# A change to a kernel

A Trainium2 kernel in raw Bass. Each change is traced through the code before it is run; then its result is given, and at the end why.

## The inputs

From the reference program:

~~~python
kernel_name = 'mk_early_fusion_d1_tok_img2048_r4_1f2298'
~~~

The reference program's inputs, by name, type and shape:

~~~text
x: float32 [8, 256, 64, 2]
txt: float32 [8, 128, 512]
L0_tok_log_dt: float32 [256]
L0_tok_log_w_real: float32 [256, 64]
L0_tok_w_imag: float32 [256, 64]
L0_attn_W_to_kv: float32 [128, 512]
L0_attn_W_compress: float32 [64, 128]
L0_attn_ln_gamma: float32 [64]
L0_attn_ln_beta: float32 [64]
L0_attn_W_q_comp: float32 [64, 64]
L0_attn_W_kv_comp: float32 [128, 64]
L0_attn_W_comp2lat: float32 [128, 64]
L0_attn_W_out_res: float32 [512, 128]
L0_attn_b_out_res: float32 [512]
L0_ffn_gate_weight: float32 [8, 512]
L0_ffn_gate_w: float32 [8, 352, 512]
L0_ffn_up_w: float32 [8, 352, 512]
L0_ffn_down_w: float32 [8, 512, 352]
L0_ffn_sh_gate_w: float32 [704, 512]
L0_ffn_sh_up_w: float32 [704, 512]
L0_ffn_sh_down_w: float32 [512, 704]
~~~

## The kernel

This version passes the check below. Parts that the changes do not touch are left out, as marked.

~~~python
from contextlib import ExitStack
import concourse.bass as bass
import numpy as np
from concourse import mybir
F32 = mybir.dt.float32
I32 = mybir.dt.int32
U32 = mybir.dt.uint32
F16 = mybir.dt.float16
ALU = mybir.AluOpType
ACT = mybir.ActivationFunctionType
AX = mybir.AxisListType
P = 128
B, H, N, D = 8, 256, 64, 512
TXT = 128
S = H + TXT
# ... lines 16 to 18 left out
DC = 64
DL = 128
E, EG = 8, 4
F = 352
KC = D // P
FCH = [(0, P), (P, P), (2 * P, F - 2 * P)]
BLK = 2 * KC * F + len(FCH) * D
# ... lines 26 to 29 left out
PW, AW = 64, 8
# ... lines 31 to 33 left out
SCALE = DC**-0.5
# ... lines 35 to 45 left out
class Steps:
    def __init__(self, sem, names, looped=False):
        self.sem, self.names, self.looped, self.done = sem, list(names), looped, 0
        assert len(set(self.names)) == len(self.names)
    def at(self, name, i=0):
        n = self.names.index(name) + 1
        if not self.looped:
            return n
        return (i + 1) * len(self.names) + n
    def last(self, i=0):
        return self.done if not self.looped else (i + 1) * len(self.names) + self.done
    def turn(self):
        self.done = 0
    def now(self, name):
        assert self.names[self.done % len(self.names)] == name, (name, self.names[self.done % len(self.names)])
        self.done += 1
        return self.sem
def columns(items):
    cols, at = {}, 0
# ... lines 65 to 76 left out
PAR, NPAR = columns([
    ("to_kv", D), ("compress_T", DC), ("out_res_T", D), ("lat_2", 2 * DC), ("q", P), ("q_rot", P), ("k", P),
# ... lines 79 to 100 left out
def rope_table():
    dim = np.arange(0, DC, 2, dtype=np.float32) / np.float32(DC)
# ... lines 103 to 122 left out
def build(nc, a):
    with ExitStack() as ctx:
# ... lines 125 to 128 left out
        def steps(name, names, looped=False):
            return Steps(sem(name), names, looped)
        big = sb("big", [P, NB * BLK])
        work = sb("work", [P, WORK])
        early = sb("early", [P, NEARLY])
        late = sb("late", [P, NLATE])
        gate_T = sb("gate_T", [P, KC * E])
        PS = ctx.enter_context(nc.psum_tensor("PS", [P, 8, 512], F32))
        def cut(tile, at, *dims):
            n = int(np.prod(dims))
            v = tile[:, at:at + n]
            if len(dims) == 1:
                return v
            names = "abcd"[:len(dims)]
            return v.rearrange(f"p ({' '.join(names)}) -> p {' '.join(names)}", **dict(zip(names, dims)))
        def ec(name):
            return early[:, EARLY[name][0]:EARLY[name][1]]
        def lc(name):
            return late[:, LATE[name][0]:LATE[name][1]]
        ident = lc("ident")
        HT0 = NB * BLK - NT * D
        htok = cut(big, HT0, NT, D)
        Q = H * AW
        Y = cut(big, 0, B * AW, P)
        U, V, ZR, ZI, KR = (cut(big, 4 * Q + k * Q, Q) for k in range(5))
        T = [cut(big, HT0 + k * Q, Q) for k in range(2)]
        G1 = [cut(big, HT0 + (2 + k) * Q, Q) for k in range(2)]
        G2 = [cut(big, HT0 + (4 + k) * Q, Q) for k in range(2)]
        SA = [cut(work, k * H, H) for k in range(16)]
        MAG = [cut(work, 16 * H + k * Q, Q) for k in range(2)]
        POW = [cut(big, 4 * Q + 5 * Q + NPAR + NROPE + k * Q, Q) for k in range(2)]
        assert 4 * Q + 5 * Q + NPAR + NROPE + 2 * Q <= HT0
        CR, CI, TZ, GR, GI, MZ = T[0], T[1], G1[0], G1[1], G2[0], G2[1]
        A1, A2, B1, B2 = (cut(big, k * Q, Q) for k in range(4))
        assert Q == HC * PW
        s_early, s_dt, s_w, s_c, s_late, s_txt = (sem(n) for n in ("s_early", "s_dt", "s_w", "s_c", "s_late", "s_txt"))
        s_store = sem("s_store")
        set_v = steps("set_v", [
            "xk", "xk2", "xf", "xf2", "xnum", "xden", "xrec", "xe", "xbits", "x", "rho", "s", "k", "k2", "s1", "s2", "s3", "r", "r2", "kz", "kz2", "rz", "den", "rden", "em", "sh2",
            "emsh", "t2", "er", "t3", "ei", "im2", "p1", "p2", "p3", "Dr", "p4", "p5", "p6", "Di", "al0", "al1",
            "be0", "be1", "A1", "A2", "U", "kI", "gI", "cI", "kR", "gR", "cR", "ZR", "ZI"])
# ... lines 170 to 176 stand in the diff
        tr_p = steps("tr_p", [f"bank{k}" for k in range(2 * B)])
        tr_v = steps("tr_v", [f"bank{k}" for k in range(0, 2 * B, 2)])
        tr_a = steps("tr_a", [f"bank{k}" for k in range(1, 2 * B, 2)])
        DT, EW, WI, RHO, S_, R, KS, RZ, SH, CH, TH, X1, X2, X3, X4, X5 = SA
        AL, BE = SH, CH
        XX, XK, XF, XTH = (cut(work, k * H, 2 * H) for k in (0, 4, 6, 8))
        def tok_sync(sp):
            sp.dma_start(cut(work, 0, 2 * H), a["dt_w"]).then_inc(s_dt, 16)
            sp.dma_start(WI, a["w_imag"]).then_inc(s_w, 16)
            sp.dma_start(early[:], a["early"]).then_inc(s_early, 16)
            sp.dma_start(CR, a["c_real"]).then_inc(s_c, 16)
            sp.dma_start(CI, a["c_imag"]).then_inc(s_c, 16)
            sp.dma_start(late[:], a["late"]).then_inc(s_late, 16)
            attn_sync(sp)
            sp.wait_ge(tok_p.sem, tok_p.at("mm1b", TURNS - 1))
            sp.dma_start(htok[:, 2::3, :], a["txt"]).then_inc(s_txt, 16)
        def tok_scalar(act):
            act.wait_ge(set_v.sem, set_v.at("xf2"))
            act.activation(XTH, XF, ACT.Tanh, scale=0.5).then_inc(set_a.now("xt"), 1)
            act.wait_ge(set_v.sem, set_v.at("rho"))
            act.activation(TH, RHO, ACT.Tanh, scale=0.5).then_inc(set_a.now("th"), 1)
            act.wait_ge(set_v.sem, set_v.at("r2"))
            act.wait_ge(s_early, 16)
            act.activation(SH, R, ACT.Sin, scale=SIN_PI).then_inc(set_a.now("sh"), 1)
            act.activation(CH, R, ACT.Sin, scale=SIN_PI, bias=ec("half_pi_low")).then_inc(set_a.now("ch"), 1)
            act.wait_ge(set_g.sem, set_g.at("mz"))
            act.activation(MZ, MZ, ACT.Exp).then_inc(set_a.now("mz"), 1)
            act.wait_ge(set_v.sem, set_v.at("cI"))
            act.activation(GI, GI, ACT.Sin, scale=-TWO_PI).then_inc(set_a.now("sinI"), 1)
# ... lines 206 to 225 stand in the diff
        def tr_out(k):
            c, a0 = k // 2, (k % 2) * 4
            return htok[:, 3 * c:3 * c + 2, a0 * PW:(a0 + 4) * PW].rearrange("p t (a b) -> p t a b", b=PW)
        def tr_in(k):
            return PS[:, 4 + k % 4, :].rearrange("p (a t b) -> p t a b", a=4, t=2)
        def over_b(x):
            return x.unsqueeze(2).broadcast_to([P, HC, PW])
        def tok_gpsimd(pool):
            pool.wait_ge(set_v.sem, set_v.at("x"))
            pool.tensor_tensor(X4, EW, EW, ALU.mult).then_inc(set_g.now("a2"), 1)
            pool.wait_ge(s_w, 16)
            pool.tensor_tensor(X5, WI, WI, ALU.mult).then_inc(set_g.now("b2"), 1)
            pool.wait_ge(set_g.sem, set_g.at("b2"))
            pool.tensor_tensor(X4, X4, X5, ALU.add).then_inc(set_g.now("m2"), 1)
            pool.wait_ge(set_v.sem, set_v.at("rho"))
            pool.wait_ge(s_early, 16)
            pool.tensor_tensor(
                MZ.rearrange("p (h a) -> p h a", a=AW), RHO.unsqueeze(2).broadcast_to([P, H, AW]),
                ec("iota_a").unsqueeze(1).broadcast_to([P, H, AW]), ALU.mult).then_inc(set_g.now("mz"), 1)
            pool.wait_ge(set_v.sem, set_v.at("rz"))
            pool.tensor_tensor(
                TZ.rearrange("p (h a) -> p h a", a=AW), RZ.unsqueeze(2).broadcast_to([P, H, AW]),
                ec("iota_al").unsqueeze(1).broadcast_to([P, H, AW]), ALU.mult).then_inc(set_g.now("tz"), 1)
            pool.wait_ge(set_v.sem, set_v.at("be1"))
            pool.wait_ge(s_c, 32)
            pool.tensor_tensor(hc(B1), hc(CR), BE.unsqueeze(2).broadcast_to([P, H, B]), ALU.mult).then_inc(set_g.now("B1"), 1)
            pool.tensor_tensor(hc(B2), hc(CI), AL.unsqueeze(2).broadcast_to([P, H, B]), ALU.mult).then_inc(set_g.now("B2"), 1)
            pool.wait_ge(set_g.sem, set_g.at("B2"))
            pool.tensor_tensor(V, B1, B2, ALU.subtract).then_inc(set_g.now("V"), 1)
            pool.sem_inc(tok_g.sem, len(tok_g.names))
            pool.wait_ge(set_v.sem, set_v.at("ZI"))
            pool.wait_ge(set_g.sem, set_g.at("V"))
            with pool.Fori(0, TURNS) as i:
                pool.wait_ge(tok_v.sem, tok_v.at("P1", i - 1))
                pool.tensor_tensor(
                    T[1].rearrange("p (h b) -> p h b", b=PW), over_b(R[:, bass.ds(i * 64 + HC, HC)]),
                    ec("iota_b").unsqueeze(1).broadcast_to([P, HC, PW]), ALU.mult).then_inc(tok_g.now("t1"), 1)
                for u in range(2):
                    pool.wait_ge(tok_v.sem, tok_v.at(f"P{u}", i - 1))
                    pool.tensor_tensor(
                        MAG[u].rearrange("p (h b) -> p h b", b=PW), over_b(RHO[:, bass.ds(i * 64 + u * 32, HC)]),
                        ec("iota_b").unsqueeze(1).broadcast_to([P, HC, PW]), ALU.mult).then_inc(tok_g.now(f"rb{u}"), 1)
                for u in range(2):
                    pool.wait_ge(tok_p.sem, tok_p.at(f"mm{u}b", i - 1))
# ... lines 270 to 275 left out
        def chunk_c(x, i, u):
            return hc(x)[:, bass.ds(i * 64 + u * 32, HC), :].unsqueeze(3).broadcast_to([P, HC, B, AW])
        def chunk_a(x, i, u):
            return x.rearrange("p (h a) -> p h a", a=AW)[:, bass.ds(i * 64 + u * 32, HC), :].unsqueeze(2).broadcast_to(
                [P, HC, B, AW])
        def tok_vector(dve):
# ... lines 282 to 392 left out
            own()
            v.tensor_tensor(ZR, MZ, GR, ALU.mult).then_inc(set_v.now("ZR"), 1)
            own()
            v.tensor_tensor(ZI, MZ, GI, ALU.mult).then_inc(set_v.now("ZI"), 1)
            dve.sem_inc(tok_v.sem, len(tok_v.names))
            own()
            dve.wait_ge(set_g.sem, set_g.at("V"))
            with dve.Fori(0, TURNS) as i:
                for u in range(2):
                    if u == 0:
                        dve.wait_ge(tok_v.sem, tok_v.at("P0", i - 1))
                        v.tensor_tensor(
                            T[0].rearrange("p (h b) -> p h b", b=PW), over_b(R[:, bass.ds(i * 64, HC)]),
                            ec("iota_b").unsqueeze(1).broadcast_to([P, HC, PW]), ALU.mult).then_inc(tok_v.now("t0"), 1)
                        dve.wait_ge(tok_v.sem, tok_v.at("t0", i))
                    else:
                        dve.wait_ge(tok_g.sem, tok_g.at("t1", i))
                        dve.wait_ge(tok_v.sem, tok_v.at("g0", i))
                    v.tensor_scalar(KR, T[u], ec("phase"), MAGIC, ALU.add, ALU.add).then_inc(tok_v.now(f"k{u}"), 1)
                    dve.wait_ge(tok_v.sem, tok_v.at(f"k{u}", i))
                    v.scalar_tensor_tensor(T[u], KR, MAGIC, T[u], ALU.subtract, ALU.subtract).then_inc(
                        tok_v.now(f"g{u}"), 1)
                    dve.wait_ge(tok_v.sem, tok_v.at(f"g{u}", i))
                    v.tensor_scalar(T[u], T[u], ec("low"), ec("high"), ALU.max, ALU.min).then_inc(tok_v.now(f"ang{u}"), 1)
                for u in range(2):
                    dve.wait_ge(tok_p.sem, tok_p.at(f"mm{u}b", i - 1))
                    v.tensor_tensor(hca(G1[u]), chunk_c(U, i, u), chunk_a(ZR, i, u), ALU.mult).then_inc(
                        tok_v.now(f"G1_{u}"), 1)
                    dve.wait_ge(tok_a.sem, tok_a.at(f"sin{u}", i))
                    v.tensor_tensor(POW[u], MAG[u], T[u], ALU.mult).then_inc(tok_v.now(f"P{u}"), 1)
            dve.wait_ge(s_late, 16)
            for k in range(0, 2 * B, 2):
                dve.wait_ge(tr_p.sem, tr_p.at(f"bank{k}"))
                v.tensor_copy(tr_out(k), tr_in(k)).then_inc(tr_v.now(f"bank{k}"), 1)
        def tok_tensor(pe):
            pe.sem_inc(tok_p.sem, len(tok_p.names))
            with pe.Fori(0, TURNS) as i:
                for u in range(2):
# ... lines 431 to 437 stand in the diff
                                out = PS[HALF * half:HALF * (half + 1), 2 * u + x, hr * 64:(hr + 1) * 64]
                                lhsT = POW[u][:, h * PW:(h + 1) * PW]
                                pe.matmul(out, lhsT, G1[u][:, h * 64:(h + 1) * 64], start=True, stop=False)
# ... lines 441 to 447 stand in the diff
                    pe.wait_ge(t.sem, t.at(f"bank{k - 4}"))
                for x in range(4):
                    mm = pe.transpose(PS[:, 4 + k % 4, x * P:(x + 1) * P], Y[:, 4 * k + x, :], ident)
                mm.then_inc(tr_p.now(f"bank{k}"), 1)
        AT0 = 4 * Q + 5 * Q
        at_next = [AT0]
        def alloc(*dims):
            at = at_next[0]
            at_next[0] += int(np.prod(dims))
            assert at_next[0] <= HT0
            return cut(big, at, *dims)
        par, rope = alloc(NPAR), alloc(NROPE)
        WCC, WSUM, WO = alloc(KC, DC), alloc(D), alloc(D)
        XN = [alloc(D) for _ in range(2)]
        XNT = [alloc(D) for _ in range(2)]
        CN, CH_T, QR, KROT, TQ, TK, VS, OT = alloc(3, 2 * DC), alloc(S), alloc(S), alloc(S), alloc(S), alloc(S), alloc(3, P), alloc(S)
        PR = [alloc(6 * P) for _ in range(2)]
        PT = [alloc(6 * P) for _ in range(2)]
        CSQ = TQ.rearrange("p (a b) -> p a b", a=3)
        st_at = [0]
        def small(*dims):
            at = st_at[0]
            st_at[0] += int(np.prod(dims))
            return cut(work, at, *dims)
        ST, MEAN, RS = small(NT, 6), small(NT), small(NT)
        CSUM, CVAR, CRS, EPS_HALF = small(6), small(6), small(6), small(6)
        NMAX, NMS, SUM, RSUM = small(2, 3), small(2, 3), small(2, 3), small(2, 3)
        def pc(name):
            return par[:, PAR[name][0]:PAR[name][1]]
        def rc(name):
            return rope[:, ROPE[name][0]:ROPE[name][1]]
        P_AT = [0, P, 3 * P]
        T_AT = [0, 3 * P, 5 * P]
        W6 = range(6)
        PAIRS = B // 2
        s_par, s_rope = sem("s_par"), sem("s_rope")
        STAT_STEPS = ["m_sum", "m_mean", "m_dev", "m_dev2", "m_ve", "m_vo", "m_eps"]
        pre_p = steps("pre_p", ["wcc", "wo"])
        pre_v = steps("pre_v", ["wsum", "wcc", "wo"] + [f"st{k}" for k in range(6)] + STAT_STEPS)
        pre_g = steps("pre_g", ["rs", "rs_rest"])
        rest_v = steps("rest_v", [f"st{k}" for k in range(6, NT)] + STAT_STEPS)
        co_v = steps("co_v", [f"x{w}" for w in W6] + ["csum", "cn", "csq", "cvar", "ceps", "chn"], True)
        co_p = steps("co_p", ["T0", "T1"] + [x for w in range(4) for x in (f"C{w}", f"T{w + 2}")] + ["C4", "C5"], True)
        co_a = steps("co_a", [f"xT{w}" for w in W6], True)
        co_g = steps("co_g", [f"hb{w}" for w in W6] + ["crs"], True)
        at_v = steps("at_v", ["q1", "q2", "q", "k1", "k2", "k"]
# ... lines 494 to 496 left out
        at_g = steps("at_g", [f"low{k}" for k in range(PIECES)], True)
        at_a = steps("at_a", ["chT", "vs", "high0", "scaled0", "high1", "scaled1"]
# ... lines 499 to 501 left out
        at_p = steps("at_p", ["ct", "q", "qr", "k", "kr", "v", "sc0", "sc1", "pt0a", "pt0b", "pt1a", "pt1b", "O0", "O1"]
# ... lines 503 to 507 left out
        def attn_tensor(pe):
            pe.wait_ge(s_par, 16)
            for c in range(KC):
                mm = pe.matmul(PS[:, 0, c * DC:(c + 1) * DC], pc("to_kv")[:, c * P:(c + 1) * P], pc("compress_T"),
                               start=True, stop=True)
            mm.then_inc(pre_p.now("wcc"), 1)
# ... lines 514 to 518 left out
            pe.sem_inc(at_p.sem, len(at_p.names))
            pe.sem_inc(co_p.sem, len(co_p.names))
            def x_T(j, w):
                pe.wait_ge(co_v.sem, co_v.at(f"x{w}", j))
                pe.wait_ge(co_a.sem, co_a.at(f"xT{w - 2}", j) if w >= 2 else co_a.at(f"xT{w + 4}", j - 1))
                for c in range(KC):
                    mm = pe.transpose(PS[:, w % 2, c * P:(c + 1) * P], XN[w % 2][:, c * P:(c + 1) * P], ident)
                mm.then_inc(co_p.now(f"T{w}"), 1)
            def compress(j, w):
# ... lines 528 to 531 left out
                for c in range(KC):
                    mm = pe.matmul(PS[:, 2, blk * P + bt * DC:blk * P + (bt + 1) * DC],
                                   XNT[w % 2][:, c * P:(c + 1) * P], WCC[:, c, :], start=(c == 0), stop=(c == KC - 1))
                mm.then_inc(co_p.now(f"C{w}"), 1)
# ... lines 536 to 542 left out
            def turn(i, ahead):
                at_p.turn()
                co_p.turn()
                j = i + 1
                pe.wait_ge(co_v.sem, co_v.at("chn", i))
                for blk in range(3):
                    mm = pe.transpose(PS[:, 3, blk * P:(blk + 1) * P], CN[:, blk, :], ident)
                mm.then_inc(at_p.now("ct"), 1)
                if ahead:
# ... lines 552 to 557 left out
                for blk in range(3):
                    mm = pe.matmul(PS[:, 3, blk * P:(blk + 1) * P], CH_T[:, blk * P:(blk + 1) * P], pc("v"), start=True, stop=True)
                mm.then_inc(at_p.now("v"), 1)
                pe.wait_ge(at_v.sem, at_v.at("k", i))
                for bt in range(2):
                    half = slice(DC * bt, DC * (bt + 1))
                    for tb in range(3):
# ... lines 565 to 567 left out
                        mm = pe.matmul(PS[:, bank, at + tb * P:at + (tb + 1) * P], ident, rc("mask"), start=False, stop=True)
                    mm.then_inc(at_p.now(f"sc{bt}"), 1)
                if ahead:
# ... lines 571 to 573 left out
                for bt in range(2):
                    pe.wait_ge(at_v.sem, at_v.at(f"pn2_{bt}", i))
                    blocks = [(sb, tb) for sb in range(3) for tb in range(sb, 3)]
                    for n, (sb, tb) in enumerate(blocks):
                        at = P_AT[tb] + sb * P
                        mm = pe.transpose(PS[:, 4 + 2 * bt + n // 4, (n % 4) * P:(n % 4 + 1) * P], PR[bt][:, at:at + P], ident)
                        if n == 3:
                            mm.then_inc(at_p.now(f"pt{bt}a"), 1)
                    mm.then_inc(at_p.now(f"pt{bt}b"), 1)
                    if ahead:
                        compress(j, bt + 2)
                        x_T(j, bt + 4)
                for bt in range(2):
# ... lines 587 to 589 left out
                    for sb in range(3):
                        mm = pe.matmul(PS[DC * bt:DC * (bt + 1), 3, sb * P:S], VS[:, sb, DC * bt:DC * (bt + 1)],
                                       PT[bt][:, T_AT[sb]:T_AT[sb] + (3 - sb) * P], start=(sb == 0), stop=(sb == 2))
                    mm.then_inc(at_p.now(f"O{bt}"), 1)
                if ahead:
# ... lines 595 to 597 left out
                for w in W6:
                    bt, tb = w // 3, w % 3
                    half = slice(DC * bt, DC * (bt + 1))
# ... lines 601 to 604 left out
            with pe.Fori(0, PAIRS - 1) as i:
                turn(i, True)
            turn(PAIRS - 1, False)
        def tile(i, w):
            return htok[:, bass.ds(i * 6 + w, 1), :].rearrange("p a d -> p (a d)")
# ... lines 610 to 628 left out
        def attn_vector(dve):
            v = nc.vector
            dve.wait_ge(s_par, 16)
            v.tensor_tensor(WSUM, pc("to_kv"), pc("out_res_T"), ALU.add).then_inc(pre_v.now("wsum"), 1)
            dve.wait_ge(pre_p.sem, pre_p.at("wcc"))
            v.tensor_copy(WCC, PS[:, 0, 0:KC * DC].rearrange("p (a b) -> p a b", a=KC)).then_inc(pre_v.now("wcc"), 1)
            dve.wait_ge(pre_p.sem, pre_p.at("wo"))
            v.tensor_copy(WO, PS[:, 1, :]).then_inc(pre_v.now("wo"), 1)
            dve.wait_ge(s_txt, 16)
            dve.wait_ge(tr_v.sem, tr_v.at(f"bank{2 * B - 2}"))
            dve.wait_ge(tr_a.sem, tr_a.at(f"bank{2 * B - 1}"))
            def first_stats(st, t):
                v.bn_stats(ST[:, t, :], htok[:, t, :]).then_inc(st.now(f"st{t}"), 1)
            for t in W6:
                first_stats(pre_v, t)
            dve.wait_ge(pre_v.sem, pre_v.last())
            moments(dve, pre_v, MEAN, RS, None, slice(0, 6))
            dve.wait_ge(pre_g.sem, pre_g.at("rs"))
            dve.sem_inc(at_v.sem, len(at_v.names))
            dve.sem_inc(co_v.sem, len(co_v.names))
            def norm(j, w):
                dve.wait_ge(co_p.sem, co_p.at(f"T{w - 2}", j) if w >= 2 else co_p.at(f"T{w + 4}", j - 1))
                v.tensor_scalar(XN[w % 2], tile(j, w), MEAN[:, bass.ds(j * 6 + w, 1)], RS[:, bass.ds(j * 6 + w, 1)],
                                ALU.subtract, ALU.mult).then_inc(co_v.now(f"x{w}"), 1)
            def norm_c(j):
                def own():
                    dve.wait_ge(co_v.sem, co_v.last(j))
                dve.wait_ge(co_p.sem, co_p.at("C5", j))
                c6 = PS[:, 2, 0:6 * DC].rearrange("p (g d) -> p g d", d=DC)
                cn6 = CN.rearrange("p a (b d) -> p (a b) d", d=DC)
                sq6 = CSQ.rearrange("p a (b d) -> p (a b) d", d=DC)
                v.tensor_reduce(CSUM, c6, AX.X, ALU.add).then_inc(co_v.now("csum"), 1)
                own()
                dve.wait_ge(at_p.sem, at_p.at("ct", j - 1))
                v.scalar_tensor_tensor(cn6, CSUM.unsqueeze(2).broadcast_to([P, 6, DC]), -1.0 / DC, c6, ALU.mult, ALU.add).then_inc(
                    co_v.now("cn"), 1)
                own()
                dve.wait_ge(at_v.sem, at_v.at("q", j - 1))
                v.tensor_tensor(sq6, cn6, cn6, ALU.mult).then_inc(co_v.now("csq"), 1)
                own()
# ... lines 669 to 674 stand in the diff
                norm(0, w)
                for k in range(3):
                    first_stats(rest_v, 6 + 3 * w + k)
# ... lines 678 to 683 stand in the diff
                co_v.turn()
                j = i + 1
                def own():
                    dve.wait_ge(at_v.sem, at_v.last(i))
                if ahead:
                    norm(j, 0)
                    norm(j, 1)
                for x, bank, out, tmp in (("q", 4, QR, TQ), ("k", 6, KROT, TK)):
                    dve.wait_ge(at_p.sem, at_p.at(x, i))
                    if x == "q":
                        dve.wait_ge(co_v.sem, co_v.at("cvar", i))
                    else:
                        own()
                    v.tensor_tensor(out, PS[:, bank, 0:S], rc("cos"), ALU.mult).then_inc(at_v.now(x + "1"), 1)
                    dve.wait_ge(at_p.sem, at_p.at(x + "r", i))
                    v.tensor_tensor(tmp, PS[:, bank + 1, 0:S], rc("sin"), ALU.mult).then_inc(at_v.now(x + "2"), 1)
                    own()
                    v.tensor_tensor(out, out, tmp, ALU.add).then_inc(at_v.now(x), 1)
                if ahead:
                    norm(j, 2)
                for bt in range(2):
                    dve.wait_ge(at_p.sem, at_p.at(f"sc{bt}", i))
                    dve.wait_ge(at_a.sem, at_a.at(f"exp{bt}_2", i - 1))
                    for tb in range(3):
                        bank, at = (5 + 2 * bt, 0) if tb == 2 else (4 + 2 * bt, tb * P)
                        v.tensor_reduce(NMAX[:, bt, tb:tb + 1], PS[:, bank, at:at + (tb + 1) * P], AX.X, ALU.max, negate=True).then_inc(
                            at_v.now(f"mx{tb}_{bt}"), 1)
                    own()
                    v.tensor_scalar(NMS[:, bt, :], NMAX[:, bt, :], SCALE, None, ALU.mult).then_inc(at_v.now(f"nms{bt}"), 1)
                if ahead:
                    norm(j, 3)
                for bt in range(2):
                    dve.wait_ge(at_a.sem, at_a.at(f"exp{bt}_2", i))
                    v.reciprocal(RSUM[:, bt, :], SUM[:, bt, :]).then_inc(at_v.now(f"rsum{bt}"), 1)
                    own()
                    for tb in range(3):
                        x = PR[bt][:, P_AT[tb]:P_AT[tb] + (tb + 1) * P]
                        v.tensor_scalar(x, x, RSUM[:, bt, tb:tb + 1], None, ALU.mult).then_inc(at_v.now(f"pn{tb}_{bt}"), 1)
                for bt in range(2):
                    dve.wait_ge(at_p.sem, at_p.at(f"pt{bt}b", i))
                    dve.wait_ge(at_p.sem, at_p.at(f"O{bt}", i - 1))
                    v.tensor_copy(PT[bt][:, 4 * P:6 * P], PS[:, 5 + 2 * bt, 0:2 * P]).then_inc(at_v.now(f"pt{bt}"), 1)
                    if ahead:
                        norm(j, bt + 4)
                if ahead:
                    norm_c(j)
                for w in W6:
# ... lines 731 to 736 stand in the diff
                        at_v.now(f"st{w}"), 1)
            with dve.Fori(0, PAIRS - 1) as i:
                turn(i, True)
            turn(PAIRS - 1, False)
        def attn_gpsimd(pool):
            pool.wait_ge(tr_p.sem, tr_p.at("bank0"))
            pool.wait_ge(s_late, 16)
            pool.tensor_copy(ident16, ident).then_inc(s_id16, 1)
            pool.wait_ge(s_gate, 16)
            high, low = GATE16[:, 0:KC * E], GATE16[:, KC * E:2 * KC * E]
            pool.tensor_tensor(gate_T[:], gate_T[:], lc("w_scale").broadcast_to([P, KC * E]), ALU.mult).then_inc(s_gate16, 1)
            pool.wait_ge(s_gate16, 1)
            pool.tensor_copy(high, gate_T[:]).then_inc(s_gate16, 1)
            pool.wait_ge(s_gate16, 2)
            pool.tensor_tensor(low, gate_T[:], high, ALU.subtract).then_inc(s_gate16, 1)
            pad_gpsimd(pool)
            pool.wait_ge(pre_v.sem, pre_v.at("m_eps"))
            pool.tensor_tensor(RS[:, 0:6], RS[:, 0:6], lc("minus_half")[:, 0:6], ALU.pow).then_inc(pre_g.now("rs"), 1)
            pool.sem_inc(at_g.sem, len(at_g.names))
            pool.sem_inc(co_g.sem, len(co_g.names))
            def bias(j, w):
                pool.wait_ge(co_v.sem, co_v.at(f"x{w}", j))
                pool.tensor_tensor(tile(j, w), tile(j, w), pc("bias"), ALU.add).then_inc(co_g.now(f"hb{w}"), 1)
            def low(i, k):
                at = part_at(i, k, 0), part_at(i, k, 1)
                pool.wait_ge(at_a.sem, at_a.at(f"scaled{k}", i))
                pool.tensor_tensor(at[1], STAGE[k % 2], at[0], ALU.subtract).then_inc(at_g.now(f"low{k}"), 1)
            def deviation(j):
                pool.wait_ge(co_v.sem, co_v.at("ceps", j))
                pool.tensor_tensor(CRS, CVAR, lc("minus_half")[:, 0:6], ALU.pow).then_inc(co_g.now("crs"), 1)
            for w in W6:
                bias(0, w)
            pool.wait_ge(rest_v.sem, rest_v.at("m_eps"))
            pool.tensor_tensor(RS[:, 6:NT], RS[:, 6:NT], lc("minus_half")[:, 6:NT], ALU.pow).then_inc(pre_g.now("rs_rest"), 1)
            deviation(0)
            def turn(i, ahead):
                at_g.turn()
                co_g.turn()
                for k in range(PIECES):
                    low(i, k)
                    if ahead and k < 5:
                        bias(i + 1, k)
                    if ahead and k == 4:
                        bias(i + 1, 5)
                        deviation(i + 1)
                pool.wait_ge(at_v.sem, at_v.at("h5", i))
                pool.dma_start(h2_d[bass.ds(i * (6 * P), 6 * P), :].rearrange("(t p) d -> p t d", p=P),
                               htok[:, bass.ds(i * 6, 6), :]).then_inc(s_h2, 16)
            with pool.Fori(0, PAIRS - 1) as i:
                turn(i, True)
            turn(PAIRS - 1, False)
        def part_at(i, k, part):
            return big[:].bitcast(F16)[:, bass.ds(i * (2 * BLK) + (part * BLK + k * PIECE), PIECE)]
        def attn_scalar(act):
            act.wait_ge(s_rope, 16)
            act.sem_inc(at_a.sem, len(at_a.names))
            act.sem_inc(co_a.sem, len(co_a.names))
            def copy_x(j, w):
                act.wait_ge(co_p.sem, co_p.at(f"T{w}", j))
                act.wait_ge(co_p.sem, co_p.at(f"C{w - 2}", j) if w >= 2 else co_p.at(f"C{w + 4}", j - 1))
                act.activation(XNT[w % 2], PS[:, w % 2, :], ACT.Copy).then_inc(co_a.now(f"xT{w}"), 1)
            def split(i, k):
                act.wait_ge(s_stage[k % 2], (i * (PIECES // 2) + (k // 2 + 1)) * 16)
                act.activation(part_at(i, k, 0), STAGE[k % 2], ACT.Copy, scale=W_SCALE).then_inc(at_a.now(f"high{k}"), 1)
                act.wait_ge(at_a.sem, at_a.at(f"high{k}", i))
                act.activation(STAGE[k % 2], STAGE[k % 2], ACT.Copy, scale=W_SCALE).then_inc(at_a.now(f"scaled{k}"), 1)
            for w in W6:
                copy_x(0, w)
            def turn(i, ahead):
                at_a.turn()
                co_a.turn()
                j = i + 1
                act.wait_ge(at_p.sem, at_p.at("ct", i))
                act.wait_ge(at_p.sem, at_p.at("v", i - 1))
                act.activation(CH_T, PS[:, 3, 0:S], ACT.Identity, scale=pc("gamma"), bias=pc("beta")).then_inc(at_a.now("chT"), 1)
                if ahead:
                    copy_x(j, 0)
                    copy_x(j, 1)
                act.wait_ge(at_p.sem, at_p.at("v", i))
                act.wait_ge(at_p.sem, at_p.at("O1", i - 1))
                act.activation(VS, PS[:, 3, 0:S].rearrange("p (a b) -> p a b", a=3), ACT.Copy).then_inc(at_a.now("vs"), 1)
                split(i, 0)
                split(i, 1)
                for bt in range(2):
                    act.wait_ge(at_v.sem, at_v.at(f"nms{bt}", i))
                    act.wait_ge(at_p.sem, at_p.at(f"pt{bt}b", i - 1))
                    for tb in range(3):
                        bank, at = (5 + 2 * bt, 0) if tb == 2 else (4 + 2 * bt, tb * P)
                        act.activation(PR[bt][:, P_AT[tb]:P_AT[tb] + (tb + 1) * P], PS[:, bank, at:at + (tb + 1) * P], ACT.Exp,
                                       scale=SCALE, bias=NMS[:, bt, tb:tb + 1], accum_out=SUM[:, bt, tb:tb + 1]).then_inc(
                            at_a.now(f"exp{bt}_{tb}"), 1)
                    if ahead:
                        copy_x(j, bt + 2)
                    split(i, bt + 2)
                for bt in range(2):
                    act.wait_ge(at_p.sem, at_p.at(f"pt{bt}a", i))
                    act.wait_ge(at_p.sem, at_p.at(f"O{bt}", i - 1))
                    act.activation(PT[bt][:, 0:4 * P], PS[:, 4 + 2 * bt, :], ACT.Copy).then_inc(at_a.now(f"pt{bt}"), 1)
                    if ahead:
                        copy_x(j, bt + 4)
                    split(i, bt + 4)
                act.wait_ge(at_p.sem, at_p.at("O1", i))
                act.wait_ge(at_p.sem, at_p.at("out5", i - 1))
                act.activation(OT, PS[:, 3, 0:S], ACT.Copy).then_inc(at_a.now("oT"), 1)
                for k in range(6, PIECES):
                    split(i, k)
            with act.Fori(0, PAIRS - 1) as i:
                turn(i, True)
            turn(PAIRS - 1, False)
# ... lines 846 to 863 left out
        RX, XS, RXT = ([cut(big, AT0 + (k * 4 + u) * D, D) for u in range(4)] for k in range(3))
        XS, RXT = [x.bitcast(F16) for x in XS], [x.bitcast(F16) for x in RXT]
# ... lines 866 to 868 left out
        AC = [small(3 * P).bitcast(F16) for _ in range(2)]
# ... lines 870 to 882 left out
        class Lg:
            x, high, low, turn, copy_high, copy_low, logit = (sem(f"lg_{n}") for n in (
                "x", "high", "low", "turn", "copy_high", "copy_low", "logit"))
        lg = Lg
        def lg_run(eng, slot):
            for u in range(4):
                slot(0, u)
            with eng.Fori(1, LG_TURNS - 1) as i:
# ... lines 891 to 894 left out
        def lg_follows(i, u, n):
            return not isinstance(i, int) or 4 * i + u + n < NT
        mom_v = steps("mom_v", STAT_STEPS)
        mom_g = steps("mom_g", ["rs"])
        ro_v = steps("ro_v", [
# ... lines 900 to 904 left out
        ro_a = steps("ro_a", ["exp"])
        ro_p = steps("ro_p", ["count"])
        def router_sync(sp):
            sp.wait_ge(tr_p.sem, tr_p.at(f"bank{2 * B - 1}"))
            with sp.Fori(0, EARLY_BLOCKS) as i:
# ... lines 910 to 912 left out
            def store_x(i, u):
                sp.wait_ge(lg.low, i * 4 + (u + 1))
                sp.dma_start(x2_d[bass.ds(i * (4 * P) + u * P, P), :], XS[u]).then_inc(s_x2[u], 16)
            with sp.Fori(0, LG_TURNS - 1) as i:
# ... lines 917 to 921 left out
        def weight_piece(block, k):
            src = a["weights"][block:block + 1] if isinstance(block, int) else a["weights"][bass.ds(block, 1)]
            return src.rearrange("a p d -> p (a d)")[:, k * PIECE:(k + 1) * PIECE]
        def router_vector(dve):
# ... lines 926 to 929 left out
            def slot(i, u):
                if lg_follows(i, u, 2):
                    r, turn = (u + 2) % 4, (u + 2) // 4
                    if not isinstance(i, int) or i or u >= 2:
                        dve.wait_ge(lg.high, i * 4 + (u - 1))
                        dve.wait_ge(lg.low, i * 4 + (u - 1))
                    t = slice(4 * i + u + 2, 4 * i + u + 3) if isinstance(i, int) else bass.ds(i * 4 + (u + 2), 1)
                    norm(r, t)
                dve.wait_ge(lg.turn, i * 4 + (u + 1))
                if not (isinstance(i, int) and i == 0):
# ... lines 940 to 1002 left out
            nc.vector.tensor_copy(MS.rearrange("p t e -> p (t e)"), PS[:, 0, 0:NT * E]).then_inc(did("before"), 1)
# ... lines 1004 to 1064 left out
        def pad_gpsimd(pool):
# ... lines 1066 to 1074 left out
            pool.sem_inc(s_pad, 1)
        def slots_gpsimd(pool):
            pool.wait_ge(s_slots0, 16)
            pool.wait_ge(ro_v.sem, ro_v.at("w1"))
            for n in range(2 * NT):
                pool.indirect_dma_start(slots_d, bass.IndirectOffsetOnAxis(ap=IDX[:, n:n + 1], axis=0),
# ... lines 1081 to 1084 left out
        def router_scalar(act):
            def high(i, u):
                r = u % 4
                act.wait_ge(lg.x, i * 4 + (u + 1))
                if not (isinstance(i, int) and 4 * i + u < 4):
                    act.wait_ge(s_x2[r], (i + u // 4) * 16)
                    act.wait_ge(lg.turn, i * 4 + (u - 3))
                act.activation(XS[r][:, 0:D], RX[r], ACT.Copy).then_inc(lg.high, 1)
            def slot(i, u):
                if lg_follows(i, u, 1):
                    high(i, u + 1)
                act.wait_ge(lg.turn, i * 4 + (u + 1))
                if not (isinstance(i, int) and i == 0):
                    act.wait_ge(lg.logit, i * 4 + (u - 3))
                act.activation(RXT[u][:, 0:D], PS[:, u % 2, 0:D // 2].bitcast(F16), ACT.Copy).then_inc(lg.copy_high, 1)
# ... lines 1100 to 1103 left out
        def router_tensor(pe):
# ... lines 1105 to 1107 left out
            def logits_of(i, u):
# ... lines 1109 to 1112 left out
                out = PS[:, 7, at:at + E] if isinstance(i, int) else PS[:, 7, bass.ds(i * (4 * E) + u * E, E)]
                for c in range(KC):
# ... lines 1115 to 1118 left out
                    mm = pe.matmul(out, x_low, g_high, start=False, stop=(c == KC - 1))
                mm.then_inc(lg.logit, 1)
            def slot(i, u):
                pe.wait_ge(lg.low, i * 4 + (u + 1))
                first = isinstance(i, int) and 4 * i + u == 0
                if not (isinstance(i, int) and 4 * i + u < 2):
                    pe.wait_ge(lg.copy_high, i * 4 + (u - 1))
                    pe.wait_ge(lg.copy_low, i * 4 + (u - 1))
                for part in range(2):
                    for c in range(KC):
                        at = part * D + c * P
                        mm = pe.transpose(PS[:, 2 * part + u % 2, 0:D // 2].bitcast(F16)[:, c * P:(c + 1) * P], XS[u][:, at:at + P], ident16)
                mm.then_inc(lg.turn, 1)
# ... lines 1132 to 1143 left out
            pe.wait_ge(ro_v.sem, ro_v.at("before"))
        class Moe:
# ... lines 1146 to 1155 left out
            def run(self, eng, slot, between=None):
# ... lines 1157 to 1160 left out
                with eng.Fori(0, self.turns) as i:
# ... lines 1162 to 1168 left out
            def from_(self, i, c, n):
                return not isinstance(i, int) or c >= n
            def ends(self, i, c):
                return c % self.nb == self.nb - 1 and not (isinstance(i, int) and self.unit(i, c) == self.units - 1)
# ... lines 1173 to 1179 left out
        XB, GB, UB, TBK, OB = 0, (1, 2), (3, 4), 5, (6, 7)
        big16 = big[:].bitcast(F16)
        def moe_tensor(pe, m, offset, x_sem, between=None):
# ... lines 1183 to 1187 left out
            def turn_x(i, t):
# ... lines 1189 to 1191 left out
                for c in range(2 * KC):
                    mm = pe.transpose(PS[:, XB, :].bitcast(F16)[:, c * P:(c + 1) * P], X16[t % 2][:, c * P:(c + 1) * P], ident16)
                mm.then_inc(m.xturn, 1)
            def product(i, c, k, wo):
                bank, done = ((GB[c % 2], m.gate), (UB[c % 2], m.up))[k]
                x = XT16[(c // nb) % 2]
                for ch in range(KC):
                    at = (k * KC + ch) * F
                    mm = passes(PS[:, bank, 0:F], x[:, ch * P:(ch + 1) * P], x[:, (KC + ch) * P:(KC + ch + 1) * P],
                                wo(at, F, P), wo(BLK + at, F, P), ch == 0, ch == KC - 1)
                mm.then_inc(done, 1)
            def turn_a(i, c):
# ... lines 1204 to 1207 left out
                for j in range(2 * len(FCH)):
                    mm = pe.transpose(PS[:, TBK, :].bitcast(F16)[:, j * P:(j + 1) * P], AC[u][:, j * P:(j + 1) * P], ident16)
                mm.then_inc(m.aturn, 1)
            def down(i, c):
# ... lines 1212 to 1216 left out
                for j, (f0, fw) in enumerate(FCH):
                    at = 2 * KC * F + j * D
                    high, low = (AT[u][0:fw, (part * len(FCH) + j) * P:(part * len(FCH) + j + 1) * P] for part in range(2))
                    mm = passes(PS[:, OB[u], :], high, low, wo(at, D, fw), wo(BLK + at, D, fw), j == 0, j == len(FCH) - 1)
                mm.then_inc(m.down, 1)
# ... lines 1222 to 1240 left out
        def moe_scalar(act, m, split=None):
            nb = m.nb
            def copy_x(i, t):
# ... lines 1244 to 1246 left out
                act.activation(XT16[t % 2], PS[:, XB, :].bitcast(F16), ACT.Copy).then_inc(m.xcopy, 1)
            def copy_a(i, c):
# ... lines 1249 to 1251 left out
                act.activation(AT[c % 2], PS[:, TBK, :].bitcast(F16)[:, 0:2 * len(FCH) * P], ACT.Copy).then_inc(m.acopy, 1)
            def slot(i, c):
# ... lines 1254 to 1267 left out
                act.activation(AC[u][:, 0:F], SG[u], ACT.Copy, scale=ARC[:, u:u + 1]).then_inc(m.high, 1)
# ... lines 1269 to 1304 left out
        def split_place(i, c, part):
            at = (EARLY_BLOCKS + c // PIECES) * 2 * BLK + part * BLK + c % PIECES * PIECE
            return big16[:, bass.ds(i * (2 * BLK) + at, PIECE)]
# ... lines 1308 to 1312 left out
        def split_scalar_high(act, i, c):
            act.wait_ge(s_late_stage, (shared.unit(i, c) + 1) * 16)
            act.activation(split_place(i, c, 0), STAGE0, ACT.Copy, scale=W_SCALE).then_inc(s_split_high, 1)
# ... lines 1316 to 1322 left out
        def routed_offset(pe, i, c):
            wo = pe.value_load(at_tile(EOFF[0:1], i, c), min_val=NSH * 2 * BLK, max_val=(NB - 1) * 2 * BLK)
            return lambda at, width, k: big16[0:k, bass.ds(wo + at, width)]
        def at_tile(x, i, t):
            return x[:, t + i * routed.tt:t + i * routed.tt + 1] if isinstance(i, int) else x[:, bass.ds(i * routed.tt + t, 1)]
# ... lines 1328 to 1350 left out
        def shared_sync(sp):
            def rows_of(x, i, t):
                return x[bass.ds(i * (shared.tt * P) + t * P, P), :]
# ... lines 1354 to 1372 left out
            with sp.Fori(0, shared.turns) as i:
# ... lines 1374 to 1380 left out
        def routed_gpsimd(pool):
            pool.wait_ge(s_slots, 16)
            pool.wait_ge(shared.xturn, NT)
            def numbers(i, t):
                x = SLOTS.rearrange("p t c -> p (t c)").bitcast(U32)
                return x[:, 2 * t:2 * t + 2] if isinstance(i, int) else x[:, bass.ds(i * 4 + t * 2, 2)]
            def gather(i, t):
# ... lines 1388 to 1392 left out
                pool.sem_inc(s_go, 1)
                pool.indirect_dma_start(X16[u], None, x2_d, bass.IndirectOffsetOnAxis(ap=G_NUM[u][:, 0:1], axis=0)).then_inc(
                    s_x[1][u], 16)
            def scatter(i, t):
# ... lines 1397 to 1399 left out
                pool.sem_inc(s_added, 1)
# ... lines 1401 to 1403 left out
                pool.sem_inc(s_go, 1)
                pool.indirect_dma_start(out_d, bass.IndirectOffsetOnAxis(ap=S_NUM[u][:, 0:1], axis=0), YO[u], None,
                                        compute_op=ALU.add).then_inc(s_add, 16)
            ahead = 3
            for t in range(ahead):
# ... lines 1409 to 1411 left out
            for t in range(2):
                gather(0, t + ahead)
                scatter(0, t)
            turns = (SLOT_TILES - ahead - 2) // 2
            with pool.Fori(0, turns) as i:
                for t in range(2, 4):
                    gather(i, t + ahead)
                    scatter(i, t)
            for t in range(2 * turns + 2, SLOT_TILES):
                if t + ahead < SLOT_TILES:
                    gather(0, t + ahead)
# ... lines 1423 to 1478 left out
def layouts(x):
    def both(t):
        return np.concatenate([t, t], 0)
    def twice(w):
        t = np.zeros((2 * DC, 2 * DC), w.dtype)
        t[:DC, :DC] = w
        t[DC:, DC:] = w
# ... lines 1486 to 1493 left out
    wq, wk, wv = x["L0_attn_W_q_comp"], x["L0_attn_W_kv_comp"][:DC], x["L0_attn_W_kv_comp"][DC:]
    rot = (np.arange(DC) + DC // 2) % DC
# ... lines 1496 to 1527 left out
~~~

## The check

Each version is built for the chip and then run in the instruction-level simulator with its race detector on. The run must end, and the outputs must be finite and agree with the reference within bounds. A version can fail by a data race, a semaphore race, a deadlock, NaN or inf, wrong values, a read of memory that it has not written, or a refusal by the build. The simulator fills memory that was never written with NaN and refuses most reads of bytes that still belong to an earlier tile. The race detector takes semaphore waits and drains, with what follows from them, as order. Queue order serves between TensorE's matmuls and transposes, except in the row-tile case below; on another engine it does not order a compute instruction's write after an earlier compute instruction's read, whatever the distance. It also counts as data races, when nothing orders them, two engines on one PSUM bank and 32-partition quadrant, reads included; two matmuls from different row tiles of one tiling mode into one bank and quadrant; and two Pool instructions in which different Q7 cores both read or both write the same 16 partitions, the cores being counted from each operand's start partition. A wait on an engine's compute instruction covers its earlier compute instructions. Most reads of SBUF or PSUM bytes last written under another tensor's name are refused, padding included.

## Change 1, to the kernel above

~~~diff
--- before.py
+++ after.py
@@ -170,7 +170,8 @@
         set_a = steps("set_a", ["xt", "th", "sh", "ch", "mz", "sinI", "sinR"])
         set_g = steps("set_g", ["a2", "b2", "m2", "mz", "tz", "B1", "B2", "V"])
         tok_v = steps("tok_v", ["t0", "k0", "g0", "ang0", "k1", "g1", "ang1", "G1_0", "P0", "G1_1", "P1"], True)
-        tok_a = steps("tok_a", ["exp0", "exp1", "sin0", "sin1", "ev0a", "ev0b", "ev1a", "ev1b"], True)
+        tok_a = steps("tok_a", ["exp0", "exp1", "sin0", "sin1"], True)
+        tok_e = steps("tok_e", ["ev0a", "ev0b", "ev1a", "ev1b"], True)
         tok_g = steps("tok_g", ["t1", "rb0", "rb1", "G2_0", "G2_1"], True)
         tok_p = steps("tok_p", ["mm0a", "mm0b", "mm1a", "mm1b"], True)
         TURNS = NCHUNK // 2
@@ -206,20 +207,30 @@
             act.wait_ge(set_v.sem, set_v.at("cR"))
             act.activation(GR, GR, ACT.Sin, scale=-TWO_PI, bias=ec("half_pi")).then_inc(set_a.now("sinR"), 1)
             act.sem_inc(tok_a.sem, len(tok_a.names))
-            with act.Fori(0, TURNS) as i:
+            act.sem_inc(tok_e.sem, len(tok_e.names))
+            def leave(i, u):
+                for x in range(2):
+                    act.wait_ge(tok_p.sem, tok_p.at(f"mm{u}{'ab'[x]}", i - 1))
+                    act.activation(
+                        Y[:, :, bass.ds(i * 32 + (u * 16 + x * 8 - 32), 8)],
+                        PS[:, 2 * u + x, :].rearrange("p (h c) -> p c h", h=8), ACT.Copy,
+                    ).then_inc(tok_e.now(f"ev{u}{'ab'[x]}"), 1)
+            def turn(i):
                 for u in range(2):
                     act.wait_ge(tok_g.sem, tok_g.at(f"rb{u}", i))
                     act.activation(MAG[u], MAG[u], ACT.Exp).then_inc(tok_a.now(f"exp{u}"), 1)
+                if not isinstance(i, int):
+                    leave(i, 0)
                 for u in range(2):
                     act.wait_ge(tok_v.sem, tok_v.at(f"ang{u}", i))
                     act.activation(T[u], T[u], ACT.Sin, scale=-TWO_PI, bias=ec("phase_rad")).then_inc(tok_a.now(f"sin{u}"), 1)
-                for u in range(2):
-                    for x in range(2):
-                        act.wait_ge(tok_p.sem, tok_p.at(f"mm{u}{'ab'[x]}", i))
-                        act.activation(
-                            Y[:, :, bass.ds(i * 32 + (u * 16 + x * 8), 8)],
-                            PS[:, 2 * u + x, :].rearrange("p (h c) -> p c h", h=8), ACT.Copy,
-                        ).then_inc(tok_a.now(f"ev{u}{'ab'[x]}"), 1)
+                if not isinstance(i, int):
+                    leave(i, 1)
+            turn(0)
+            with act.Fori(1, TURNS) as i:
+                turn(i)
+            leave(TURNS, 0)
+            leave(TURNS, 1)
             for k in range(1, 2 * B, 2):
                 act.wait_ge(tr_p.sem, tr_p.at(f"bank{k}"))
                 act.activation(tr_out(k), tr_in(k), ACT.Copy).then_inc(tr_a.now(f"bank{k}"), 1)
@@ -431,7 +442,7 @@
                     pe.wait_ge(tok_v.sem, tok_v.at(f"P{u}", i))
                     pe.wait_ge(tok_g.sem, tok_g.at(f"G2_{u}", i))
                     for x in range(2):
-                        pe.wait_ge(tok_a.sem, tok_a.at(f"ev{u}{'ab'[x]}", i - 1))
+                        pe.wait_ge(tok_e.sem, tok_e.at(f"ev{u}{'ab'[x]}", i - 1))
                         for hr in range(8):
                             for half in range(2):
                                 h = half * 16 + x * 8 + hr
@@ -441,7 +452,7 @@
                                 mm = pe.matmul(out, lhsT, G2[u][:, h * 64:(h + 1) * 64], start=False, stop=True)
                         mm.then_inc(tok_p.now(f"mm{u}{'ab'[x]}"), 1)
             pe.wait_ge(s_late, 16)
-            pe.wait_ge(tok_a.sem, tok_a.at("ev1b", TURNS - 1))
+            pe.wait_ge(tok_e.sem, tok_e.at("ev1b", TURNS - 1))
             for k in range(2 * B):
                 if k >= 4:
                     t = tr_v if k % 2 == 0 else tr_a
@@ -669,6 +680,8 @@
                 v.tensor_reduce(CVAR, sq6, AX.X, ALU.add).then_inc(co_v.now("cvar"), 1)
                 own()
                 v.tensor_scalar(CVAR, CVAR, 1.0 / DC, LN_EPS, ALU.mult, ALU.add).then_inc(co_v.now("ceps"), 1)
+            def norm_c_end(j):
+                cn6 = CN.rearrange("p a (b d) -> p (a b) d", d=DC)
                 dve.wait_ge(co_g.sem, co_g.at("crs", j))
                 v.tensor_tensor(cn6, cn6, CRS.unsqueeze(2).broadcast_to([P, 6, DC]), ALU.mult).then_inc(co_v.now("chn"), 1)
             for w in W6:
@@ -678,6 +691,7 @@
             dve.wait_ge(rest_v.sem, rest_v.last())
             moments(dve, rest_v, MEAN, RS, None, slice(6, NT))
             norm_c(0)
+            norm_c_end(0)
             dve.wait_ge(pre_g.sem, pre_g.at("rs_rest"))
             def turn(i, ahead):
                 at_v.turn()
@@ -731,6 +745,8 @@
                     dve.wait_ge(at_p.sem, at_p.at(f"out{w}", i))
                     dve.wait_ge(co_g.sem, co_g.at("hb5", i))
                     v.tensor_tensor(tile(i, w), PS[:, 4 + w % 4, :], tile(i, w), ALU.add).then_inc(at_v.now(f"h{w}"), 1)
+                if ahead:
+                    norm_c_end(j)
                 for w in W6:
                     dve.wait_ge(at_v.sem, at_v.at(f"h{w}", i))
                     v.bn_stats(ST[:, bass.ds(i * 6 + w, 1), :].rearrange("p a d -> p (a d)"), tile(i, w)).then_inc(
~~~

### Trace

1. Hunks in order.
   - Names: `tok_a` shrinks to `exp0, exp1, sin0, sin1`; a new looped semaphore `tok_e` holds `ev0a, ev0b, ev1a, ev1b`.
   - `tok_scalar`: the evacuation of PS banks 0 to 3 into Y becomes `leave(i, u)`, delayed by one turn. Turn 0 is peeled, the loop runs from 1, and two `leave(TURNS, u)` calls follow.
   - PE loop: the bank-free wait moves to `tok_e`.
   - PE tail: the final wait becomes `tok_e.at("ev1b", TURNS - 1)`.
   - `norm_c` loses its `crs` wait and its `chn` multiply, which become `norm_c_end`. It is called after `norm_c(0)`, and in a turn after the `h{w}` adds. CN, CRS, `co_v` and `co_g` are touched.

2. Sizes. Q = H*AW = 256*8 = 2048 and Q = HC*PW with PW = 64, so HC = 32. A turn takes 64 heads (`i * 64`), so four turns cover 256. Y is [128, 64, 128] over `big` columns 0 to 8191.

3. Do the step names still match during tracing? `turn(0)` calls `tok_a.now` for exp0, exp1, sin0, sin1. The loop body calls the same four again, and `done % 4` restarts at 0. `tok_e.now` is called four times in the body and four times after it, in listed order. Both assertions hold.

4. Semaphore values. `act.sem_inc(tok_e.sem, 4)` precedes everything. PE turn 0 waits for `at(ev.., -1)` = 1 to 4, met by that one increment. The body at i = 1 evacuates turn 0 and raises 5 to 8; PE turn 1 waits for 5 to 8. At i = 3 turn 2 leaves, raising 13 to 16, which PE turn 3 awaits. The tail evacuates turn 3, raising 17 to 20; `at("ev1b", 3)` = 16 + 4 = 20. For `tok_a`, DVE's `sin0` at turn 0 is 4 + 3 = 7: increment 4, exp0 5, exp1 6, sin0 7. The counts agree.

5. Are Y's columns right? `i * 32 + (u * 16 + x * 8 - 32)`: at i = 1, u = 0, x = 0 gives 0; at i = 3, u = 1, x = 1 gives 88; at i = 4 the last is 120 to 127. The start stays non-negative because the loop begins at 1. Every column block is written once, and the tail passes a plain integer, as `tile(0, w)` also does to `bass.ds`.

6. Could the delay close a cycle? ACT turn i does exp(i), leave(i,0), sin(i), leave(i,1).
   - exp(i) needs `rb{u}` of i, for which Pool needs `P1` of i-1 and must have passed `mm1b` of i-2 for G2. That product needed only ev1b(i-3), issued at ACT turn i-2.
   - leave(i,0) needs mm0(i-1), which needs P0(i-1), G2_0(i-1) and ev0(i-2), all from work before ACT turn i.
   - sin(i) needs `ang{u}` of i, resting on t0 and t1, which need P0 and P1 of i-1 but no ev.
   - leave(i,1) needs mm1(i-1), while PE turn i needs ev1(i-1) only before mm1(i).
   Every edge goes backwards. At i = 1 and at the tail the same chain holds, so no hang arises here.

7. PSUM: can PE overwrite a bank before ACT reads it, or meet ACT in it? PE at turn i, u, x waits for ev(u,x) of i-1 before its start matmul into bank 2u+x. ACT reads that bank after `tok_p.at(mm.., i - 1)`. While ACT reads bank 0 of turn i-1, PE can be in banks 1 to 3, never in 0. The Trainium skill's PSUM page makes bank and quadrant the unit of collision; the two semaphores order each unit.

8. What order did the old evacuation give to exp and sin that is now gone? exp(i) used to follow ev(i-1) and thus mm(i-1). MAG[u] is rewritten by Pool after `P{u}` of i-1, the only printed reader of exp's result, and exp waits for `rb{u}`. T[0] is refilled after P0(i-1) and T[1] after `tok_v.at("P1", i - 1)`. PE reads POW, G1 and G2, not MAG or T; DVE waits for `mm{u}b` of i-1 before rewriting G1 and POW. DVE's product reads MAG after waiting for sin, which lies later than exp on ACT and so covers it. Pool's G2 body is in left-out lines; its preceding wait on `mm{u}b` is printed. The removed edges were not needed by printed accesses.

9. Does Y land on live bytes? Y covers A1, A2, B1, B2. The first leave follows mm0a(0), which follows P0(0); DVE entered its loop only after `own()` and V's wait, so U and V have finished reading them. The Y transposes wait for `tok_e` = 20, covering all sixteen evacuations. `tr_out` writes follow those transposes, and the later reuse of PS bank 0 by `wcc` is on PE after that wait.

10. `norm_c_end`. Tracing order in `co_v` is x0 to x5, csum, cn, csq, cvar, ceps, chn; the h adds use `at_v`, so chn still comes twelfth. For j = 0 it follows `norm_c(0)` directly. `cn6` is rebuilt locally, so the name exists.

11. Does moving chn past h5 deadlock? Pool computes crs(j) at k = 4 after ceps(j), before it waits for h5. h{w}(i) needs `out{w}` and hb5(i), not chn(j). PE waits for chn(j) only at the start of turn j, after out5(i). ACT's oT and the splits do not wait on chn. DVE therefore reaches `norm_c_end` and goes on.

12. Are the buffers still safe? csq's read of CN is covered by `own()` before cvar, and chn writes CN after that. CRS(j+1) is written after ceps(j+1), which follows chn(j) on DVE, so the old read is covered. CVAR is rewritten only after DVE waited for crs. TQ's next write waits for cvar as before. CN's next rewrite by cn waits for `ct`, whose transpose waited for chn.

13. Forecast. No fault was found in values, banks, order or counts. The riskiest new access is ACT reading a bank one turn late while PE wants it for the next turn; `pe.wait_ge(tok_e.sem, tok_e.at(f"ev{u}{'ab'[x]}", i - 1))` closes it. The remaining doubt is a possible use of `tok_a` evacuation names in left-out lines, which nothing printed shows. A pass is expected.

Verdict before the run: it passes the check (chance of passing: 90 in 100).

### Result

The version passed the check.

## Why change 1 passed

A near version failed with a semaphore race:

~~~text
SemaphoreRace: DVE (I-2351) waits for semaphore $111 tok_a >= 13, which can be met by Activation (I-358) (incremented it to 8), Activation (I-360) (incremented it to 9), Activation (I-362) (incremented it to 10), Activation (I-363) (incremented it to 12), Activation (I-365) (incremented it to 13) and also by Activation (I-358) (incremented it to 8), Activation (I-360) (incremented it to 9), Activation (I-363) (incremented it to 12), Activation (I-368) (incremented it to 16): on hardware the wait may pass after either.
~~~

From that version to this one (the hunks that bear on the fault; 5 others are left out):

~~~diff
--- before.py
+++ after.py
@@ -171,5 +171,6 @@
         set_g = steps("set_g", ["a2", "b2", "m2", "mz", "tz", "B1", "B2", "V"])
         tok_v = steps("tok_v", ["t0", "k0", "g0", "ang0", "k1", "g1", "ang1", "G1_0", "P0", "G1_1", "P1"], True)
-        tok_a = steps("tok_a", ["exp0", "exp1", "ev0a", "ev0b", "sin0", "sin1", "ev1a", "ev1b"], True)
+        tok_a = steps("tok_a", ["exp0", "exp1", "sin0", "sin1"], True)
+        tok_e = steps("tok_e", ["ev0a", "ev0b", "ev1a", "ev1b"], True)
         tok_g = steps("tok_g", ["t1", "rb0", "rb1", "G2_0", "G2_1"], True)
         tok_p = steps("tok_p", ["mm0a", "mm0b", "mm1a", "mm1b"], True)
@@ -207,9 +208,6 @@
             act.activation(GR, GR, ACT.Sin, scale=-TWO_PI, bias=ec("half_pi")).then_inc(set_a.now("sinR"), 1)
             act.sem_inc(tok_a.sem, len(tok_a.names))
+            act.sem_inc(tok_e.sem, len(tok_e.names))
             def leave(i, u):
-                if isinstance(i, int) and i == 0:
-                    act.sem_inc(tok_a.sem, 2)
-                    tok_a.now(f"ev{u}a"), tok_a.now(f"ev{u}b")
-                    return
                 for x in range(2):
                     act.wait_ge(tok_p.sem, tok_p.at(f"mm{u}{'ab'[x]}", i - 1))
@@ -217,22 +215,20 @@
                         Y[:, :, bass.ds(i * 32 + (u * 16 + x * 8 - 32), 8)],
                         PS[:, 2 * u + x, :].rearrange("p (h c) -> p c h", h=8), ACT.Copy,
-                    ).then_inc(tok_a.now(f"ev{u}{'ab'[x]}"), 1)
+                    ).then_inc(tok_e.now(f"ev{u}{'ab'[x]}"), 1)
             def turn(i):
                 for u in range(2):
                     act.wait_ge(tok_g.sem, tok_g.at(f"rb{u}", i))
                     act.activation(MAG[u], MAG[u], ACT.Exp).then_inc(tok_a.now(f"exp{u}"), 1)
-                leave(i, 0)
+                if not isinstance(i, int):
+                    leave(i, 0)
                 for u in range(2):
                     act.wait_ge(tok_v.sem, tok_v.at(f"ang{u}", i))
                     act.activation(T[u], T[u], ACT.Sin, scale=-TWO_PI, bias=ec("phase_rad")).then_inc(tok_a.now(f"sin{u}"), 1)
-                leave(i, 1)
+                if not isinstance(i, int):
+                    leave(i, 1)
             turn(0)
             with act.Fori(1, TURNS) as i:
                 turn(i)
-            act.sem_inc(tok_a.sem, 2)
-            tok_a.now("exp0"), tok_a.now("exp1")
             leave(TURNS, 0)
-            act.sem_inc(tok_a.sem, 2)
-            tok_a.now("sin0"), tok_a.now("sin1")
             leave(TURNS, 1)
             for k in range(1, 2 * B, 2):
~~~

The place most easily broken is DVE's wait before `v.tensor_tensor(POW[u], MAG[u], T[u], ALU.mult)`: `tok_a` must not reach its value before sin0 is done.

In the near version the wait for sin0 of turn 0 is 8 + 5 = 13. The intended sum is 8 from the opening increment, exp0 9, exp1 10, the first skipped `leave`'s `act.sem_inc(tok_a.sem, 2)` 12, sin0 13. But the second skipped `leave` adds another 2 (I-368, "incremented it to 16"). The message's other set is 8 + 1 + 2 + 2 = 13, with neither exp1 nor sin0. Both bare increments are sequencer work. The Trainium skill's PSUM page says the sequencer waits only for earlier instructions to be dispatched, so such an increment is no completion signal. Page and message agree.

The passing version gives evacuation its own `tok_e` and replaces the skip by `if not isinstance(i, int)`. On `tok_a` the sole bare increment left is the opening `act.sem_inc(tok_a.sem, len(tok_a.names))`; all later ones ride on Exp or Sin. So 7 needs 4 plus exp0, exp1 and sin0. `tok_e` likewise has one opening bare increment, then only evacuations. Chip behaviour: not run.

The trace in hindsight. The forecast was right. Step 4 decided it: 4, 5, 6, 7 for `tok_a` and 4 up to 20 for `tok_e`, with the bare increment ahead of all counted work. It did not ask whether a bare increment could stand in for an unfinished activation, the near version's fault.

Step 6 is false twice. "needed only ev1b(i-3)": mm1b also waits for P1 and G2_1 of i-2 and, through mm1a before it, ev1a(i-3). "but no ev": P1(i-1) follows G1_1(i-1) on DVE, which waits for mm1b(i-2), hence ev1b(i-3). Both edges still point backwards.

Step 8 rested partly on Pool's left-out G2 lines, and step 9's bank 0 reuse on a call order not printed. The pass settles step 13's doubt about old `tok_a` names.

To carry over. When a delayed pipeline stage is skipped on its first trip, check whether a bare `sem_inc` stands in for the skipped steps on a semaphore that also counts engine completions: it may fire before earlier activations finish and let a later wait pass.
